# A change to a kernel

A Trainium2 kernel in Tile for eight cores. Each change is traced through the code before it is run; then its result is given, and at the end why.

## The inputs

From the reference program:

~~~python
kernel_name = 'mk_prb_d1_jaxref_r4_dbcecd'
_drawn_inputs = setup_float32
def setup_float32(seed: int=0):
    np.random.seed(seed)
    _w = jnp.asarray
    def _L0_attn_setup():
        import jax, jax.numpy as jnp
        import numpy as np
        B, L, D_IN, D_OUT, H, WIN = (1, 512, 256, 256, 16, 64)
        D_H = D_OUT // H
        key = jax.random.key(0)
        ks = jax.random.split(key, 5)
        s = 0.02
        return {'x': jax.random.normal(ks[0], (B, L, D_IN), dtype=jnp.float32), 'Wq': jax.random.normal(ks[1], (D_IN, D_OUT), dtype=jnp.float32) * s, 'Wk': jax.random.normal(ks[2], (D_IN, D_OUT), dtype=jnp.float32) * s, 'Wv': jax.random.normal(ks[3], (D_IN, D_OUT), dtype=jnp.float32) * s, 'Wo': jax.random.normal(ks[4], (D_OUT, D_IN), dtype=jnp.float32) * s}
    _L0_attn_in = _L0_attn_setup()
    def _L0_ffn_setup():
        import jax, jax.numpy as jnp
        import numpy as np
        EPS = 1e-06
        LN_EPS = 1e-05
        def _absmean_core(W):
            gamma = jnp.mean(jnp.abs(W)) + EPS
            Ws = W / gamma
            Wq = jnp.sign(Ws) * jnp.minimum(jnp.round(jnp.abs(Ws)), 1.0)
            return (Wq, gamma)
        @jax.custom_vjp
        def absmean(W):
            return _absmean_core(W)[0]
        def _absmean_fwd(W):
            Wq, gamma = _absmean_core(W)
            return (Wq, gamma)
        def _absmean_bwd(gamma, g):
            return (g / gamma,)
        absmean.defvjp(_absmean_fwd, _absmean_bwd)
        def layernorm(x, w, b, eps=LN_EPS):
            mu = jnp.mean(x, axis=-1, keepdims=True)
            var = jnp.mean((x - mu) ** 2, axis=-1, keepdims=True)
            return (x - mu) * jax.lax.rsqrt(var + eps) * w + b
        key = jax.random.key(0)
        k1, k2, k3 = jax.random.split(key, 3)
        d, h = (256, 1024)
        B, T = (8, 512)
        return {'x': jax.random.normal(k1, (B, T, d), jnp.float32), 'W_fc': jax.random.normal(k2, (h, d), jnp.float32), 'ln_w': jnp.ones((h,), jnp.float32), 'ln_b': jnp.zeros((h,), jnp.float32), 'W_proj': jax.random.normal(k3, (d, h), jnp.float32)}
    _L0_ffn_in = _L0_ffn_setup()
    _d = {'L0_attn_x': _L0_attn_in['x'], 'L0_attn_Wq': _L0_attn_in['Wq'], 'L0_attn_Wk': _L0_attn_in['Wk'], 'L0_attn_Wv': _L0_attn_in['Wv'], 'L0_attn_Wo': _L0_attn_in['Wo'], 'L0_ffn_W_fc': _L0_ffn_in['W_fc'], 'L0_ffn_ln_w': _L0_ffn_in['ln_w'], 'L0_ffn_ln_b': _L0_ffn_in['ln_b'], 'L0_ffn_W_proj': _L0_ffn_in['W_proj']}
    _x0 = _d['L0_attn_x']
    _d['L0_attn_x'] = jax.random.normal(jax.random.fold_in(jax.random.key(0), 1), (8, 512, 256), dtype=_x0.dtype)
    del _x0
    return _d
def setup_float32(seed=0):
    import zlib
    import numpy as np
    out = dict(_drawn_inputs(seed))
    spreads = {'L0_ffn_ln_w': (1.0, 0.2), 'L0_ffn_ln_b': (0.0, 0.1)}
    factors = {'L0_attn_Wq': 8.0, 'L0_attn_Wk': 8.0, 'L0_attn_Wv': 8.0, 'L0_attn_Wo': 8.0}
    for name, (base, spread) in spreads.items():
        noise = np.random.default_rng([zlib.crc32(name.encode()), seed]).standard_normal(out[name].shape)
        drawn = base * np.exp(spread * noise) if base else spread * noise
        out[name] = jnp.asarray(drawn.astype(out[name].dtype))
    for name, factor in factors.items():
        out[name] = (out[name] * factor).astype(out[name].dtype)
    return out
def setup_inputs():
    return {k: jnp.asarray(v).astype(jnp.bfloat16) for k, v in setup_float32(0).items()}
~~~

## The kernel

This version passes the check below.

~~~python
import concourse.bass as bass
import concourse.tile as tile
from concourse import mybir
from concourse.libnrt import (
    PhysicalAddress,
    get_dma_mask_from_physical,
    logical_to_physical_core_id,
)
FP32 = mybir.dt.float32
BF16 = mybir.dt.bfloat16
ALU = mybir.AluOpType
ACTF = mybir.ActivationFunctionType
ENG = mybir.EngineType
ALL8 = ("core_a", "core_b", "hbm")
CHIP = [list(range(8))]
LO, HI = 1e-33, 1e33
def input_shard_spec():
    return {
        "L0_attn_x": (ALL8, None, None),
        "L0_ffn_W_fc": (ALL8, None),
        "L0_ffn_W_proj": (None, ALL8),
        "L0_ffn_ln_w": (ALL8,),
        "L0_ffn_ln_b": (ALL8,),
    }
def _root_of(arm):
    r = arm.logical % 8
    return logical_to_physical_core_id(arm.logical - r, arm.node_id_4, trn_type="TRN2")
def kernel(tc, ins, outs):
    nc = tc.nc
    out = outs[0]
    x = ins["L0_attn_x"]
    with (
        tc.sbuf_pool(name="const", bufs=1) as cp,
        tc.sbuf_pool(name="big", bufs=1) as bp,
        tc.sbuf_pool(name="work", bufs=4) as wp,
        tc.psum_pool(name="psc", bufs=2) as psc,
        tc.psum_pool(name="pmm", bufs=2) as pmm,
        tc.psum_pool(name="ppc", bufs=2) as ppc,
        tc.manual_schedule(engines={ENG.PE, ENG.Activation, ENG.DVE, ENG.Pool, ENG.SP}),
    ):
        x_sb = bp.tile([128, 4, 256], BF16, name="x_sb")
        xv = x[0].rearrange("(t p) d -> p t d", p=128)
        wfc = bp.tile([128, 256], BF16, name="wfc")
        wpj = bp.tile([128, 2, 128], BF16, name="wpj")
        W = {n: bp.tile([128, 2, 256], BF16, name=n) for n in ("Wq", "Wk", "Wv", "Wo")}
        lw2 = cp.tile([128, 2], BF16, name="lw2")
        def load_w(e, n):
            e.dma_start(out=W[n][:], in_=ins["L0_attn_" + n][:, :].rearrange("(c p) n -> p c n", p=128))
        nc.sync.dma_start(out=x_sb[:, 0:2], in_=xv[:, 0:2])
        nc.scalar.dma_start(out=x_sb[:, 2:4], in_=xv[:, 2:4])
        nc.sync.dma_start(out=wfc[:], in_=ins["L0_ffn_W_fc"][:, :])
        nc.scalar.dma_start(out=wpj[:], in_=ins["L0_ffn_W_proj"][:, :].rearrange("(c p) h -> p c h", p=128))
        load_w(nc.sync, "Wq")
        load_w(nc.sync, "Wk")
        load_w(nc.sync, "Wv")
        nc.sync.dma_start(out=lw2[:, 0:1], in_=ins["L0_ffn_ln_w"][:].unsqueeze(1))
        nc.sync.dma_start(out=lw2[:, 1:2], in_=ins["L0_ffn_ln_b"][:].unsqueeze(1))
        load_w(nc.sync, "Wo")
        wz = cp.tile([128, 512], BF16, name="wz")
        nc.vector.memset(wz[:], 0.0)
        ones = cp.tile([128, 128], BF16, name="ones")
        nc.vector.memset(ones[:], 1.0)
        zm = cp.tile([128, 64], BF16, name="zm")
        nc.vector.memset(zm[:], -20.0)
        hm_a = cp.tile([128, 2, 4], FP32, name="hm_a")
        nc.vector.memset(hm_a[:], 0.25)
        onesf = cp.tile([128, 128], FP32, name="onesf")
        nc.vector.memset(onesf[:], 1.0)
        eps5 = cp.tile([128, 1], FP32, name="eps5")
        nc.vector.memset(eps5[:], 1e-5)
        xnT = bp.tile([128, 2, 512], BF16, name="xnT")
        kT = bp.tile([128, 2, 576], BF16, name="kT")
        nc.vector.memset(kT[:, :, 0:64], 0.0)
        vt = bp.tile([128, 4, 2, 16, 17], BF16, name="vt")
        nc.vector.memset(vt[:, :, 1, :, 16:17], 1.0)
        nc.vector.memset(vt[0:64, 0, 0], 0.0)
        MW = 520
        mine = bp.tile([128, MW], BF16, name="mine")
        nc.vector.memset(mine[:, 512:MW], 1.0 / 1024)
        inv = cp.tile([128, 1], BF16, name="inv")
        nc.vector.memset(inv[:], 1.0 / 1024)
        tot1 = bp.tile([128, 2], FP32, name="tot1")
        tot8 = bp.tile([128, 8, 2], FP32, name="tot8")
        every = bp.tile([128, 8, MW], BF16, name="every")
        recv = [bp.tile([128, 8, 256], BF16, name=f"recv{t}") for t in range(4)]
        mhalf = cp.tile([128, 4], FP32, name="mhalf")
        nc.gpsimd.memset(mhalf[:], -0.5)
        ident = cp.tile([128, 128], BF16, name="ident")
        nc.gpsimd.affine_select(out=ident[:], in_=ones[:], pattern=[[-1, 128]], compare_op=ALU.is_equal,
                                fill=0.0, base=0, channel_multiplier=1)
        hm_b = cp.tile([128, 2, 4], FP32, name="hm_b")
        nc.gpsimd.affine_select(out=hm_b[:], in_=hm_a[:], pattern=[[-64, 2], [-16, 4]], compare_op=ALU.is_ge,
                                fill=0.0, base=0, channel_multiplier=1)
        hm_c = cp.tile([128, 2, 4], FP32, name="hm_c")
        nc.gpsimd.affine_select(out=hm_c[:], in_=hm_b[:], pattern=[[64, 2], [16, 4]], compare_op=ALU.is_ge,
                                fill=0.0, base=15, channel_multiplier=-1)
        mkT = cp.tile([128, 128], BF16, name="mkT")
        for r in range(2):
            p = slice(64 * r, 64 * r + 64)
            nc.gpsimd.affine_select(out=mkT[p, 0:64], in_=zm[p, :], pattern=[[1, 64]], compare_op=ALU.is_ge,
                                    fill=-1e30, base=-1, channel_multiplier=-1)
            nc.gpsimd.affine_select(out=mkT[p, 64:128], in_=zm[p, :], pattern=[[-1, 64]], compare_op=ALU.is_ge,
                                    fill=-1e30, base=0, channel_multiplier=1)
        with tc.collective(replica_groups=CHIP, shared_outs=[tot8[:], every[:]] + [r_[:, 1:8] for r_ in recv], sems=6) as cc:
            junkp = psc.tile([128, 2, 512], FP32, name="junkp", tag="sc")
            for k in range(8):
                nc.tensor.matmul(junkp[:, k % 2], ones[:], wz[:], start=True, stop=True)
            st = wp.tile([128, 4, 6], FP32, name="st")
            mv = wp.tile([128, 4, 2], FP32, name="mv")
            rs = wp.tile([128, 4], FP32, name="rs")
            ve = wp.tile([128, 4], FP32, name="ve")
            xn = bp.tile([128, 4, 256], BF16, name="xn")
            hm = cp.tile([128, 4], FP32, name="hm")
            id2 = cp.tile([128, 64], BF16, name="id2")
            asum = wp.tile([128, 2], FP32, name="asum")
            junk = wp.tile([128, 256], BF16, name="junk")
            junk2 = wp.tile([128, 256], BF16, name="junk2")
            def bn(t):
                nc.vector.bn_stats(st[:, t], x_sb[:, t])
            def ag(t):
                nc.vector.bn_aggr(mv[:, t], st[:, t])
            def rstd(t):
                nc.vector.tensor_scalar(ve[:, t:t + 1], mv[:, t, 1:2], 1e-5, None, ALU.add)
                nc.gpsimd.tensor_tensor(rs[:, t:t + 1], ve[:, t:t + 1], mhalf[:, 0:1], ALU.pow)
            def xnorm(t):
                nc.vector.tensor_scalar(xn[:, t], x_sb[:, t], mv[:, t, 0:1], rs[:, t:t + 1], ALU.subtract, ALU.mult)
            def xtr(t, pool, tag):
                pxt = pool.tile([128, 2, 128], BF16, name="pxt", tag=tag)
                for c in range(2):
                    nc.tensor.transpose(pxt[:, c], xn[:, t, c * 128:(c + 1) * 128], ident[:])
                return pxt
            def xev(t, pxt):
                nc.scalar.copy(xnT[:, :, 128 * t:128 * t + 128], pxt[:])
            nc.scalar.activation(junk[:], wfc[:], ACTF.Abs, accum_out=asum[:, 0:1])
            nc.scalar.activation(junk2[:], wpj[:].rearrange("p c h -> p (c h)"), ACTF.Abs, accum_out=asum[:, 1:2])
            nc.vector.tensor_tensor(hm[:], hm_c[:, 0], hm_c[:, 1], ALU.add)
            nc.vector.tensor_tensor(id2[:], ident[:, 0:64], ident[:, 64:128], ALU.add)
            bn(0)
            ag(0)
            rstd(0)
            bn(1)
            ag(1)
            rstd(1)
            bn(2)
            xnorm(0)
            xnorm(1)
            bn(3)
            ag(2)
            rstd(2)
            ag(3)
            rstd(3)
            px0 = xtr(0, pmm, "mm")
            px1 = xtr(1, pmm, "mm")
            xev(0, px0)
            xev(1, px1)
            ptot = psc.tile([128, 2], FP32, name="ptot", tag="sc")
            nc.tensor.matmul(ptot[:], onesf[:], asum[:], start=True, stop=True)
            nc.vector.tensor_copy(tot1[:], ptot[:])
            xnorm(2)
            xnorm(3)
            inc = cc.remote_dma_broadcast_einops(tot8[:], tot1[:], remote_sem=cc.sems[0], repeat="R p f -> S p R f")
            cc.wait_inc(cc.sems[0], inc, acquire=[tot8[:]])
            qm = bp.tile([128, 2, 8, 4, 64], BF16, name="qm")
            qT = bp.tile([128, 2, 512], BF16, name="qT")
            def proj_mm(w, hf, pool, tag):
                pq = pool.tile([128, 2, 256], FP32, name="p" + w, tag=tag)
                for g in range(2):
                    for c in range(2):
                        nc.tensor.matmul(pq[:, g], W[w][:, c, g * 128:(g + 1) * 128],
                                         xnT[:, c, 256 * hf:256 * hf + 256], start=c == 0, stop=c == 1)
                return pq
            def q_evac(pq, hf):
                nc.scalar.copy(qT[:, :, 256 * hf:256 * hf + 256], pq[:])
            def k_evac(pq, hf):
                nc.scalar.copy(kT[:, :, 64 + 256 * hf:320 + 256 * hf], pq[:])
            def q_mask(hf, heads=(0, 1, 2, 3)):
                for i in heads:
                    nc.vector.tensor_scalar(qm[:, :, 4 * hf:4 * hf + 4, i, :],
                                            qT[:, :, 256 * hf:256 * hf + 256].rearrange("p g (b q) -> p g b q", q=64),
                                            hm[:, i:i + 1], None, ALU.mult)
            def v_mm(hf, pool, tag):
                pv = pool.tile([128, 2, 256], FP32, name="pv", tag=tag)
                for u in range(2):
                    t = 2 * hf + u
                    for c in range(2):
                        nc.tensor.matmul(pv[:, u], xnT[:, c, 128 * t:128 * t + 128], W["Wv"][:, c, :], start=c == 0, stop=c == 1)
                return pv
            def v_evac(pv, hf):
                ts = slice(2 * hf, 2 * hf + 2)
                (nc.vector.tensor_copy if hf else nc.scalar.copy)(vt[:, ts, 1, :, 0:16], pv[:].rearrange("p u (h d) -> p u h d", d=16))
                n = 2 - hf
                nc.sync.dma_start(out=vt[64:128, ts, 0], in_=vt[0:64, ts, 1])
                nc.sync.dma_start(out=vt[0:64, 2 * hf + 1:2 * hf + 1 + n, 0], in_=vt[64:128, 2 * hf:2 * hf + n, 1])
            def scores(n):
                t, g = divmod(n, 2)
                ps = psc.tile([128, 2, 4, 2, 64], FP32, name="ps", tag="sc")
                rows = [slice(0, 64), slice(64, 128)]
                for r in range(2):
                    nc.tensor.matmul(ps[:, r].rearrange("p i b q -> p (i b q)"), mkT[rows[r], :],
                                     id2[rows[r], :].unsqueeze(1).to_broadcast([64, 8, 64]),
                                     start=True, stop=False, tile_position=(64 * r, 0))
                for bb in range(2):
                    b = 2 * t + bb
                    for r in range(2):
                        nc.tensor.matmul(ps[:, r, :, bb, :], kT[rows[r], g, 64 * b:64 * b + 128], qm[rows[r], g, b],
                                         start=False, stop=bb == 1, tile_position=(64 * r, 0))
                return ps
            def expo(ps):
                pr = wp.tile([128, 8, 128], BF16, name="pr")
                nc.scalar.activation(pr[:].rearrange("p h q -> p (h q)"), ps[:].rearrange("p r i b q -> p (r i b q)"), ACTF.Exp)
                return pr
            pcs_ = {}
            def pvmm(n, pr):
                t, g = divmod(n, 2)
                if g == 0:
                    pcs_[t] = ppc.tile([128, 2, 8, 17], FP32, name="pc", tag="pc")
                pc = pcs_[t]
                for h in range(8):
                    for bb in range(2):
                        nc.tensor.matmul(pc[64 * bb:64 * bb + 64, g, h, :], pr[:, h, 64 * bb:64 * bb + 64],
                                         vt[:, t, bb, g * 8 + h, :], start=True, stop=True, tile_position=(0, 64 * bb))
            cxs = {}
            cT = bp.tile([128, 4, 2, 128], BF16, name="cT")
            base = bp.tile([128, 4, 256], FP32, name="base")
            base2 = bp.tile([128, 4, 256], FP32, name="base2")
            xb = bp.tile([128, 2, 256], FP32, name="xb")
            rd = bp.tile([128, 4, 2, 8], FP32, name="rd")
            def norm(t):
                pc = pcs_[t]
                cx = wp.tile([128, 2, 8, 16], BF16, name="cx")
                nc.vector.reciprocal(rd[:, t], pc[:, :, :, 16])
                nc.vector.tensor_tensor(cx[:], pc[:, :, :, 0:16], rd[:, t].unsqueeze(3).to_broadcast([128, 2, 8, 16]), ALU.mult)
                cxs[t] = cx
            def ctr(t):
                pt = pmm.tile([128, 2, 128], BF16, name="pt", tag="mm")
                for g in range(2):
                    nc.tensor.transpose(pt[:, g], cxs[t][:, g].rearrange("p h d -> p (h d)"), ident[:])
                nc.vector.tensor_copy(cT[:, t], pt[:])
            def wo(t):
                po = pmm.tile([128, 256], FP32, name="po", tag="mm")
                for c in range(2):
                    nc.tensor.matmul(po[:], cT[:, t, c], W["Wo"][:, c, :], start=c == 0, stop=c == 1)
                if t < 2:
                    nc.vector.tensor_tensor(base[:, t], po[:], x_sb[:, t], ALU.add)
                else:
                    nc.vector.tensor_tensor(base2[:, t], po[:], xb[:, t - 2], ALU.add)
            th = wp.tile([128, 2], FP32, name="th")
            nth = wp.tile([128, 2], FP32, name="nth")
            tern = {}
            ws = (wfc[:], wpj[:].rearrange("p c h -> p (c h)"))
            def thresholds():
                nc.vector.tensor_reduce(th[:], tot8[:].rearrange("p r f -> p f r"), mybir.AxisListType.X, ALU.add)
                nc.vector.tensor_scalar(nth[:], th[:], -0.5 / 262144.0, -0.5e-6, ALU.mult, ALU.add)
                nc.vector.tensor_scalar(th[:], th[:], 0.5 / 262144.0, 0.5e-6, ALU.mult, ALU.add)
            def ternary(i):
                tb = wp.tile([128, 256], BF16, name="tb")
                nc.vector.tensor_scalar(tb[:], ws[i], nth[:, i:i + 1], None, ALU.is_lt)
                tern[i] = bp.tile([128, 256], BF16, name=f"tern{i}")
                nc.vector.scalar_tensor_tensor(tern[i][:], ws[i], th[:, i:i + 1], tb[:], ALU.is_gt, ALU.subtract)
            tpT = bp.tile([128, 2, 128], BF16, name="tpT")
            pr = {}
            pq0 = proj_mm("Wq", 0, ppc, "pc")
            pk0 = proj_mm("Wk", 0, ppc, "pc")
            pv0 = v_mm(0, psc, "sc")
            q_evac(pq0, 0)
            k_evac(pk0, 0)
            px2 = xtr(2, pmm, "mm")
            px3 = xtr(3, pmm, "mm")
            q_mask(0)
            xev(2, px2)
            xev(3, px3)
            v_evac(pv0, 0)
            def unit(n):
                pr[n] = expo(scores(n))
            unit(0)
            thresholds()
            ternary(1)
            ternary(0)
            unit(1)
            pv1 = v_mm(1, pmm, "mm")
            pq1 = proj_mm("Wq", 1, ppc, "pc")
            pk1 = proj_mm("Wk", 1, ppc, "pc")
            q_evac(pq1, 1)
            k_evac(pk1, 1)
            pw = pmm.tile([128, 4, 128], BF16, name="pw", tag="mm")
            for i, k in enumerate((1, 0)):
                for c in range(2):
                    nc.tensor.transpose(pw[:, 2 * i + c], tern[k][:, c * 128:(c + 1) * 128], ident[:])
            v_evac(pv1, 1)
            nc.vector.tensor_copy(tpT[:], pw[:, 0:2])
            nc.vector.tensor_copy(mine[:, 0:256], pw[:, 2:4].rearrange("p a b -> p (a b)"))
            nc.vector.tensor_scalar(mine[:, 256:512], tpT[:].rearrange("p a b -> p (a b)"), lw2[:, 0:1], None, ALU.mult)
            q_mask(1, (0,))
            unit(2)
            pbp = pmm.tile([128, 2, 2], FP32, name="pbp", tag="mm")
            for c in range(2):
                nc.tensor.matmul(pbp[:, :, c], tpT[:, c], lw2[:], start=True, stop=True)
            nc.vector.tensor_copy(mine[:, 513:517], pbp[:].rearrange("p a c -> p (a c)"))
            nc.vector.tensor_tensor(mine[:, 517:519], pbp[:, 0], mine[:, 513:515], ALU.subtract)
            inc = cc.remote_dma_broadcast_einops(every[:], mine[:], remote_sem=cc.sems[1], repeat="R p f -> S p R f")
            cc.wait_inc(cc.sems[1], inc, acquire=[every[:]])
            q_mask(1, (1, 2, 3))
            unit(3)
            pvmm(0, pr[0])
            pvmm(1, pr[1])
            norm(0)
            unit(4)
            unit(5)
            pvmm(2, pr[2])
            pvmm(3, pr[3])
            ctr(0)
            norm(1)
            unit(6)
            unit(7)
            pvmm(4, pr[4])
            pvmm(5, pr[5])
            flag = wp.tile([1, 1], mybir.dt.int32, name="flag")
            def guard():
                rdf = rd[:].rearrange("p t g h -> p (t g h)")
                cl = wp.tile([128, 64], FP32, name="cl")
                nc.vector.tensor_scalar(cl[:], rdf, LO, HI, ALU.max, ALU.min)
                eq = wp.tile([128, 64], FP32, name="eq")
                cnt = wp.tile([128, 1], FP32, name="cnt")
                nc.vector.scalar_tensor_tensor(eq[:], cl[:], 1.0, rdf, ALU.mult, ALU.is_equal, accum_out=cnt[:])
                return cnt
            def guard_flag(cnt):
                pf = ppc.tile([1, 1], FP32, name="pf", tag="pc")
                nc.tensor.matmul(pf[:], cnt[:], onesf[:, 0:1], start=True, stop=True)
                nc.vector.tensor_copy(flag[:], pf[:])
            def guard_value():
                return nc.values_load(flag[:], engines=[ENG.PE, ENG.DVE, ENG.Pool], min_val=0, max_val=8192,
                                      skip_runtime_bounds_check_because="only compared with 8192, never an address")
            def exact():
                ebase = wp.tile([128, 1], FP32, name="ebase")
                fm = wp.tile([128, 4], FP32, name="fm")
                se = wp.tile([128, 8, 128], FP32, name="se")
                mx = wp.tile([128, 8], FP32, name="mx")
                ee = wp.tile([128, 8, 128], BF16, name="ee")
                pre = wp.tile([128, 8, 128], BF16, name="pre")
                cx = wp.tile([128, 2, 8, 16], BF16, name="cxe")
                qs = wp.tile([128, 2, 2, 4, 64], BF16, name="qs")
                ks = wp.tile([128, 2, 192], BF16, name="ks")
                vs = wp.tile([128, 2, 16, 17], BF16, name="vs")
                ct = wp.tile([128, 2, 128], BF16, name="ct")
                rows = [slice(0, 64), slice(64, 128)]
                fa = ppc.tile([128, 512], FP32, name="fa", tag="pc")
                pc = ppc.tile([128, 2, 8, 17], FP32, name="pce", tag="pc")
                sc4 = fa[:].rearrange("p (i k) -> p i k", k=128)
                tp8 = fa[:].bitcast(BF16).rearrange("p (h k) -> p h k", k=128)
                flat = "p h k -> p (h k)"
                sem = tc.alloc_semaphore("exact")
                over = tc.alloc_semaphore("exact_over")
                tiles = [ebase, fm, se, mx, ee, pre, cx, fa, pc, qs, ks, vs, ct, rd, base, base2, qm, kT, vt, id2, mkT, ident, W["Wo"], x_sb, bc]
                steps = [0]
                per_t = 34
                it = [None]
                def run(e, f, *a):
                    if steps[0] or it[0] is not None:
                        e.wait_ge(sem, steps[0] if it[0] is None else it[0] * per_t + steps[0])
                    f(*a).then_inc(sem, 1)
                    steps[0] += 1
                def vec(f, *a):
                    run(nc.vector, f, *a)
                def pe_scores(g, r):
                    for bb in range(2):
                        q = slice(64 * bb, 64 * bb + 64)
                        pos = (64 * r, 64 * bb)
                        nc.tensor.matmul(sc4[q], id2[rows[r], :], mkT[rows[r], :].unsqueeze(1).to_broadcast([64, 4, 128]),
                                         start=True, stop=False, tile_position=pos)
                        for i in range(4):
                            i_ = nc.tensor.matmul(sc4[q, i], qs[rows[r], g, bb, i],
                                                  ks[rows[r], g, 64 * bb:64 * bb + 128], start=False, stop=i == 3,
                                                  tile_position=pos)
                    return i_
                def pe_tr(srcs):
                    for h, s in enumerate(srcs):
                        i_ = nc.tensor.transpose(tp8[:, h], s, ident[:])
                    return i_
                def pe_pv(g):
                    for h in range(8):
                        for bb in range(2):
                            q = slice(64 * bb, 64 * bb + 64)
                            i_ = nc.tensor.matmul(pc[q, g, h, :], pre[:, h, q], vs[:, bb, g * 8 + h, :],
                                                  start=True, stop=True, tile_position=(0, 64 * bb))
                    return i_
                def pe_wo():
                    for c in range(2):
                        i_ = nc.tensor.matmul(fa[:, 0:256], ct[:, c], W["Wo"][:, c, :], start=c == 0, stop=c == 1)
                    return i_
                with tc.tile_critical(name="exact", done={(over, 1): tiles}):
                    run(nc.gpsimd, nc.gpsimd.memset, ebase[:], 2.718281828459045)
                    vec(nc.vector.memset, fm[:], 0.0)
                    vec(nc.vector.memset, fm[0:64, 0:1], -1e30)
                    with nc.Fori(0, 4, engines=[ENG.PE, ENG.DVE, ENG.Pool]) as t:
                        it[0] = t
                        first = steps[0]
                        one = bass.ds(t, 1)
                        vec(nc.vector.tensor_copy, qs[:], qm[:, :, bass.ds(2 * t, 2)])
                        vec(nc.vector.tensor_copy, ks[:], kT[:, :, bass.ds(128 * t, 192)])
                        vec(nc.vector.tensor_copy, vs[:], vt[:, one].squeeze(1))
                        for g in range(2):
                            for r in range(2):
                                run(nc.tensor, pe_scores, g, r)
                                vec(nc.vector.tensor_copy, se[:, 4 * r:4 * r + 4], sc4)
                            vec(nc.vector.tensor_scalar, se[:, :, 0:64], se[:, :, 0:64], fm[:, bass.ds(t, 1)], None, ALU.add)
                            vec(nc.vector.tensor_reduce, mx[:], se[:], mybir.AxisListType.X, ALU.max)
                            vec(nc.vector.tensor_tensor, se[:], se[:], mx[:].unsqueeze(2).to_broadcast([128, 8, 128]), ALU.subtract)
                            vec(nc.vector.tensor_scalar, se[:], se[:], -87.0, None, ALU.max)
                            run(nc.gpsimd, nc.gpsimd.tensor_tensor, ee[:].rearrange(flat), ebase[:].to_broadcast([128, 1024]),
                                se[:].rearrange(flat), ALU.pow)
                            run(nc.tensor, pe_tr, [ee[:, h] for h in range(8)])
                            vec(nc.vector.tensor_copy, pre[:], tp8)
                            run(nc.tensor, pe_pv, g)
                        rdt = rd[:, bass.ds(t, 1)].squeeze(1)
                        vec(nc.vector.reciprocal, rdt, pc[:, :, :, 16])
                        vec(nc.vector.tensor_tensor, cx[:], pc[:, :, :, 0:16], rdt.unsqueeze(3).to_broadcast([128, 2, 8, 16]), ALU.mult)
                        run(nc.tensor, pe_tr, [cx[:, k].rearrange("p h d -> p (h d)") for k in range(2)])
                        vec(nc.vector.tensor_copy, ct[:], tp8[:, 0:2])
                        run(nc.tensor, pe_wo)
                        vec(nc.vector.tensor_tensor, base[:, one].squeeze(1), fa[:, 0:256], x_sb[:, one].squeeze(1), ALU.add)
                        run(nc.gpsimd, nc.gpsimd.tensor_tensor, base2[:, one].squeeze(1), base[:, one].squeeze(1), bc[:, 0], ALU.add)
                        assert steps[0] - first == per_t, steps[0] - first
                    nc.gpsimd.wait_ge(sem, first + 4 * per_t)
                    nc.gpsimd.memset(ebase[:], 0.0).then_inc(over, 1)
            def ffn1(t):
                ph = psc.tile([128, 8, 128], FP32, name="ph", tag="sc")
                for j in range(8):
                    for c in range(2):
                        nc.tensor.matmul(ph[:, j], every[:, j, c * 128:(c + 1) * 128], xnT[:, c, 128 * t:128 * t + 128],
                                         start=c == 0, stop=c == 1)
                return ph
            def ffn1_half(t, k, pool, tag):
                ph = pool.tile([128, 4, 128], FP32, name="phh", tag=tag)
                for j in range(4):
                    for c in range(2):
                        nc.tensor.matmul(ph[:, j], every[:, 4 * k + j, c * 128:(c + 1) * 128],
                                         xnT[:, c, 128 * t:128 * t + 128], start=c == 0, stop=c == 1)
                return ph
            def gelu(ph):
                gT = wp.tile([128, 8, 128], BF16, name="gT")
                nc.scalar.activation(gT[:].rearrange("p j n -> p (j n)"), ph[:].rearrange("p j n -> p (j n)"), ACTF.Gelu)
                return gT
            def sq(gT):
                g2 = wp.tile([128, 8, 128], BF16, name="g2")
                nc.vector.tensor_tensor(g2[:], gT[:], gT[:], ALU.mult)
                return g2
            def addbias(t):
                if t < 2:
                    nc.gpsimd.tensor_tensor(base2[:, t], base[:, t], bc[:, 0], ALU.add)
                else:
                    nc.gpsimd.tensor_tensor(xb[:, t - 2], x_sb[:, t], bc[:, 0], ALU.add)
            def ffn2(gT, g2, pool=pmm, tag="mm"):
                pg = pool.tile([128, 258], FP32, name="pg", tag=tag)
                for j in range(8):
                    nc.tensor.matmul(pg[:, 0:257], gT[:, j], every[:, j, 256:513], start=j == 0, stop=j == 7)
                for j in range(8):
                    nc.tensor.matmul(pg[:, 257:258], g2[:, j], inv[:], start=j == 0, stop=j == 7)
                return pg[:, 0:256], pg[:, 256:257], pg[:, 257:258]
            def moments(gT, g2):
                pm = ppc.tile([128, 2], FP32, name="pm", tag="pc")
                for k, g_ in enumerate((gT, g2)):
                    for j in range(8):
                        nc.tensor.matmul(pm[:, k:k + 1], g_[:, j], inv[:], start=j == 0, stop=j == 7)
                return pm[:, 0:1], pm[:, 1:2]
            def main2_half(gT, k, pool, tag):
                pg = pool.tile([128, 128], FP32, name="pgh", tag=tag)
                for j in range(8):
                    nc.tensor.matmul(pg[:], gT[:, j], every[:, j, 256 + 128 * k:384 + 128 * k], start=j == 0, stop=j == 7)
                return pg[:]
            def main2(gT, pool=pmm, tag="mm"):
                pg = pool.tile([128, 256], FP32, name="pgm", tag=tag)
                for j in range(8):
                    nc.tensor.matmul(pg[:], gT[:, j], every[:, j, 256:512], start=j == 0, stop=j == 7)
                return pg[:]
            def var(mu, e2):
                m2 = wp.tile([128, 1], FP32, name="m2")
                nc.vector.scalar_tensor_tensor(m2[:], mu, mu, eps5[:], ALU.mult, ALU.subtract)
                va = wp.tile([128, 1], FP32, name="va")
                nc.vector.tensor_scalar(va[:], e2, m2[:], 1e-5, ALU.subtract, ALU.max)
                return va
            def rsq(va):
                rr = wp.tile([128, 1], FP32, name="rr")
                nc.gpsimd.tensor_tensor(rr[:], va[:], mhalf[:, 0:1], ALU.pow)
                return rr
            def stats(mu, e2):
                return rsq(var(mu, e2))
            def center(pg, mu):
                tm = wp.tile([128, 256], FP32, name="tm")
                nc.vector.scalar_tensor_tensor(tm[:], bc[:, 1], mu, pg, ALU.mult, ALU.add)
                return tm
            def fin(t, tm, rr):
                nc.vector.scalar_tensor_tensor(recv[t][:, 0], tm[:], rr[:], base2[:, t], ALU.mult, ALU.add)
            def exchange(tiles):
                tok = [slice(t * 128, (t + 1) * 128) for t in range(4)]
                for arm in tc.SwitchCoreId([ENG.Pool, ENG.SP], n=256):
                    r = arm.logical % 8
                    root = _root_of(arm)
                    if r:
                        pa_ = PhysicalAddress.from_phys(root, node_id=arm.node_id_4)
                        mask = get_dma_mask_from_physical(int(arm) % 128, root)
                        for t in tiles:
                            cc.remote_dma(recv[t][:, r], recv[t][:, 0], remote_sem=cc.sems[2 + t], pid=pa_.pnc,
                                          routing_id=pa_.rid, dma_engine_mask=mask)
                    else:
                        tot = 0
                        for k in range(1, 8):
                            ph_ = logical_to_physical_core_id(arm.logical + k, arm.node_id_4, trn_type="TRN2")
                            tot += bin(get_dma_mask_from_physical(ph_, root)).count("1")
                        for t in tiles:
                            cc.wait_inc(cc.sems[2 + t], tot, acquire=[recv[t][:, 1:8]])
                            nc.sync.dma_start(out=out[:, tok[t], :].rearrange("r p d -> p r d"), in_=recv[t][:])
            def sq_act(gT):
                g2 = wp.tile([128, 8, 128], BF16, name="g2")
                nc.scalar.activation(g2[:], gT[:], ACTF.Square)
                return g2
            def sq_both(gT):
                g2 = wp.tile([128, 8, 128], BF16, name="g2")
                nc.scalar.activation(g2[:, 0:3], gT[:, 0:3], ACTF.Square)
                nc.vector.tensor_tensor(g2[:, 3:8], gT[:, 3:8], gT[:, 3:8], ALU.mult)
                return g2
            bsum = wp.tile([128, 6], FP32, name="bsum")
            csc = wp.tile([128, 2], FP32, name="csc")
            b16 = wp.tile([128, 6], BF16, name="b16")
            bc = bp.tile([128, 2, 256], FP32, name="bc")
            gT = {}
            g2 = {}
            pg = {}
            mu = {}
            e2 = {}
            rr = {}
            tm = {}
            nc.vector.tensor_reduce(bsum[:], every[:, :, 513:519].rearrange("p r f -> p f r"), mybir.AxisListType.X, ALU.add)
            nc.vector.tensor_copy(b16[:, 0:2], bsum[:, 2:4])
            nc.vector.scalar_tensor_tensor(csc[:], bsum[:, 0:2], -1.0, bsum[:, 4:6], ALU.mult, ALU.subtract)
            nc.vector.tensor_copy(b16[:, 2:4], csc[:])
            nc.vector.tensor_tensor(b16[:, 4:6], csc[:], b16[:, 2:4], ALU.subtract)
            norm(2)
            wo(0)
            ctr(1)
            ph = ffn1(0)
            gT[0] = gelu(ph)
            pb = pmm.tile([128, 2, 256], FP32, name="pb", tag="mm")
            for c in range(2):
                nc.tensor.matmul(pb[:, 0, c * 128:(c + 1) * 128], b16[:, c:c + 1].to_broadcast([128, 128]), ident[:],
                                 start=True, stop=True)
            for c in range(2):
                for k in range(2):
                    nc.tensor.matmul(pb[:, 1, c * 128:(c + 1) * 128], b16[:, 2 + 2 * k + c:3 + 2 * k + c].to_broadcast([128, 128]),
                                     ident[:], start=k == 0, stop=k == 1)
            nc.vector.tensor_copy(bc[:], pb[:])
            addbias(2)
            addbias(3)
            addbias(0)
            pvmm(6, pr[6])
            pvmm(7, pr[7])
            norm(3)
            cnt = guard()
            wo(1)
            addbias(1)
            ph = ffn1(1)
            gT[1] = gelu(ph)
            guard_flag(cnt)
            ctr(2)
            ctr(3)
            g2[0] = sq(gT[0])
            pg[0], mu[0], e2[0] = ffn2(gT[0], g2[0], psc, "sc")
            g2[1] = sq_act(gT[1])
            va0 = var(mu[0], e2[0])
            wo(2)
            wo(3)
            good = guard_value()
            with tc.If(good != 8192, preferred_fallthrough_block=False):
                exact()
            rr[0] = rsq(va0)
            tm[0] = center(pg[0], mu[0])
            fin(0, tm[0], rr[0])
            ph = ffn1(2)
            gT[2] = gelu(ph)
            mu[1], e2[1] = moments(gT[1], g2[1])
            rr[1] = stats(mu[1], e2[1])
            pg[1] = main2(gT[1])
            pha = ffn1_half(3, 0, psc, "sc")
            phb = ffn1_half(3, 1, pmm, "mm")
            gT[3] = wp.tile([128, 8, 128], BF16, name="gT")
            g2[3] = wp.tile([128, 8, 128], BF16, name="g2")
            for k, p in enumerate((pha, phb)):
                nc.scalar.activation(gT[3][:, 4 * k:4 * k + 4], p[:], ACTF.Gelu)
            g2[2] = sq(gT[2])
            tm[1] = center(pg[1], mu[1])
            fin(1, tm[1], rr[1])
            exchange((0, 1))
            mu[2], e2[2] = moments(gT[2], g2[2])
            pg[2] = main2(gT[2])
            rr[2] = stats(mu[2], e2[2])
            nc.scalar.activation(g2[3][:, 4:8], gT[3][:, 4:8], ACTF.Square)
            nc.vector.tensor_tensor(g2[3][:, 0:4], gT[3][:, 0:4], gT[3][:, 0:4], ALU.mult)
            mu[3], e2[3] = moments(gT[3], g2[3])
            pga = main2_half(gT[3], 0, psc, "sc")
            pgb = main2_half(gT[3], 1, pmm, "mm")
            tm[2] = center(pg[2], mu[2])
            rr[3] = stats(mu[3], e2[3])
            fin(2, tm[2], rr[2])
            tmh = []
            for k, p in enumerate((pga, pgb)):
                h = slice(128 * k, 128 * k + 128)
                t_ = wp.tile([128, 128], FP32, name="tmh")
                nc.vector.scalar_tensor_tensor(t_[:], bc[:, 1, h], mu[3], p, ALU.mult, ALU.add)
                tmh.append((h, t_))
            for h, t_ in tmh:
                nc.vector.scalar_tensor_tensor(recv[3][:, 0, h], t_[:], rr[3][:], base2[:, 3, h], ALU.mult, ALU.add)
            exchange((2, 3))
~~~

## The check

Each version is built for the chip and then run in the instruction-level simulator with its race detector on. The run must end, and the outputs must be finite and agree with the reference within bounds. A version can fail by a data race, a semaphore race, a deadlock, NaN or inf, wrong values, a read of memory that it has not written, or a refusal by the build. The simulator fills memory that was never written with NaN and refuses most reads of bytes that still belong to an earlier tile. Tile gives a tile its slot at its first write; tiles of one tag take their slots in the order in which the code first writes them, while other ready work may be reordered; a deadlock over slots is found when the kernel is built.

## Change 1, to the kernel above

~~~diff
--- before.py
+++ after.py
@@ -108,7 +108,6 @@
             st = wp.tile([128, 4, 6], FP32, name="st")
             mv = wp.tile([128, 4, 2], FP32, name="mv")
             rs = wp.tile([128, 4], FP32, name="rs")
-            ve = wp.tile([128, 4], FP32, name="ve")
             xn = bp.tile([128, 4, 256], BF16, name="xn")
             hm = cp.tile([128, 4], FP32, name="hm")
             id2 = cp.tile([128, 64], BF16, name="id2")
@@ -120,17 +119,17 @@
             def ag(t):
                 nc.vector.bn_aggr(mv[:, t], st[:, t])
             def rstd(t):
-                nc.vector.tensor_scalar(ve[:, t:t + 1], mv[:, t, 1:2], 1e-5, None, ALU.add)
-                nc.gpsimd.tensor_tensor(rs[:, t:t + 1], ve[:, t:t + 1], mhalf[:, 0:1], ALU.pow)
+                nc.gpsimd.scalar_tensor_tensor(rs[:, t:t + 1], mv[:, t, 1:2], 1e-5, mhalf[:, 0:1], ALU.add, ALU.pow)
             def xnorm(t):
                 nc.vector.tensor_scalar(xn[:, t], x_sb[:, t], mv[:, t, 0:1], rs[:, t:t + 1], ALU.subtract, ALU.mult)
-            def xtr(t, pool, tag):
-                pxt = pool.tile([128, 2, 128], BF16, name="pxt", tag=tag)
-                for c in range(2):
-                    nc.tensor.transpose(pxt[:, c], xn[:, t, c * 128:(c + 1) * 128], ident[:])
+            def xtr(t, n=1):
+                pxt = pmm.tile([128, n, 2, 128], BF16, name="pxt", tag="mm")
+                for k in range(n):
+                    for c in range(2):
+                        nc.tensor.transpose(pxt[:, k, c], xn[:, t + k, c * 128:(c + 1) * 128], ident[:])
                 return pxt
-            def xev(t, pxt):
-                nc.scalar.copy(xnT[:, :, 128 * t:128 * t + 128], pxt[:])
+            def xev(t, pxt, n=1):
+                nc.scalar.copy(xnT[:, :, 128 * t:128 * (t + n)].rearrange("p c (k m) -> p k c m", m=128), pxt[:])
             nc.scalar.activation(junk[:], wfc[:], ACTF.Abs, accum_out=asum[:, 0:1])
             nc.scalar.activation(junk2[:], wpj[:].rearrange("p c h -> p (c h)"), ACTF.Abs, accum_out=asum[:, 1:2])
             nc.vector.tensor_tensor(hm[:], hm_c[:, 0], hm_c[:, 1], ALU.add)
@@ -143,19 +142,19 @@
             rstd(1)
             bn(2)
             xnorm(0)
-            xnorm(1)
-            bn(3)
             ag(2)
             rstd(2)
+            ptot = psc.tile([128, 2], FP32, name="ptot", tag="sc")
+            nc.tensor.matmul(ptot[:], onesf[:], asum[:], start=True, stop=True)
+            xnorm(1)
+            nc.vector.tensor_copy(tot1[:], ptot[:])
+            bn(3)
             ag(3)
             rstd(3)
-            px0 = xtr(0, pmm, "mm")
-            px1 = xtr(1, pmm, "mm")
+            px0 = xtr(0)
+            px1 = xtr(1)
             xev(0, px0)
             xev(1, px1)
-            ptot = psc.tile([128, 2], FP32, name="ptot", tag="sc")
-            nc.tensor.matmul(ptot[:], onesf[:], asum[:], start=True, stop=True)
-            nc.vector.tensor_copy(tot1[:], ptot[:])
             xnorm(2)
             xnorm(3)
             inc = cc.remote_dma_broadcast_einops(tot8[:], tot1[:], remote_sem=cc.sems[0], repeat="R p f -> S p R f")
@@ -261,14 +260,23 @@
             pr = {}
             pq0 = proj_mm("Wq", 0, ppc, "pc")
             pk0 = proj_mm("Wk", 0, ppc, "pc")
-            pv0 = v_mm(0, psc, "sc")
-            q_evac(pq0, 0)
+            pv0 = v_mm(0, pmm, "mm")
+            px2 = xtr(2, 2)
+            def first_mask(e, i):
+                src = pq0[:, :, 0:128].rearrange("p g (b q) -> p g b q", q=64)
+                if e is nc.scalar:
+                    e.activation(qm[:, :, 0:2, i, :], src, ACTF.Copy, scale=hm[:, i:i + 1])
+                else:
+                    e.tensor_scalar(qm[:, :, 0:2, i, :], src, hm[:, i:i + 1], None, ALU.mult)
+            first_mask(nc.scalar, 3)
+            for i in range(3):
+                first_mask(nc.vector, i)
             k_evac(pk0, 0)
-            px2 = xtr(2, pmm, "mm")
-            px3 = xtr(3, pmm, "mm")
-            q_mask(0)
-            xev(2, px2)
-            xev(3, px3)
+            nc.scalar.copy(qT[:, :, 128:256], pq0[:, :, 128:256])
+            xev(2, px2, 2)
+            for i in range(4):
+                nc.vector.tensor_scalar(qm[:, :, 2:4, i, :], qT[:, :, 128:256].rearrange("p g (b q) -> p g b q", q=64),
+                                        hm[:, i:i + 1], None, ALU.mult)
             v_evac(pv0, 0)
             def unit(n):
                 pr[n] = expo(scores(n))
~~~

### Trace

1. Hunks, in order.
   - Hunk 1 drops the tile `ve` (`wp`, 16 bytes per partition).
   - Hunk 2, `rstd`: a DVE add and a Pool pow become one `nc.gpsimd.scalar_tensor_tensor` on `mv`, `mhalf`, `rs`.
   - Hunk 2, `xtr`/`xev`: they take a tile count `n`, always use `pmm` tag "mm", with `pxt` of `[128, n, 2, 128]` BF16.
   - Hunk 3 moves the `ptot` matmul and its copy to `tot1` ahead of the first transposes, and moves `xnorm(1)` and `bn(3)` later on DVE.
   - Hunk 4 moves `pv0` from `psc` "sc" to `pmm` "mm", joins `px2` and `px3` into one tile, fills `qm` blocks 0 and 1 directly from `pq0` on ACT and DVE, and writes only columns 128:256 of `qT` for half 0.

2. `ve`. Its only users were the two old lines of `rstd`, both replaced. `exact()` lists its tiles by name and `ve` is not among them. No dangling name remains.

3. `rstd`. The new line is `scalar_tensor_tensor(rs[:, t:t + 1], mv[:, t, 1:2], 1e-5, mhalf[:, 0:1], ALU.add, ALU.pow)`. The argument order agrees with the DVE call `scalar_tensor_tensor(m2[:], mu, mu, eps5[:], ...)`: out, in0, scalar, in1, op0, op1. The value is (var + 1e-5) ** -0.5, as before.
   Are the operands legal for Pool? `mv`, `mhalf` and `rs` are all FP32 tiles in SBUF pools, so the Trainium skill's bar on GpSimd touching PSUM is not met. Pool already runs `ALU.pow` with the same exponent in the old line. Whether the builder takes this opcode on Pool is something the Trainium skill does not say. That stays open as a small risk.
   Writers: `ag(t)` on DVE writes `mv[:, t]` before `rstd(t)` in each call sequence, and `mhalf` is a Pool memset near the top. All operands start at partition 0 and each core reads its own partitions. Tile orders DVE before Pool through `mv`, and Pool before DVE through `rs`.

4. `xtr` and `xev` with n = 1. `pxt[:, 0, c]` receives the transpose of `xn[:, t, c*128:...]`. `xev(0)` writes `xnT[:, :, 0:128]` viewed as `p k c m` with k = 1: shape [128,1,2,128], equal to `pxt[:]`. For t = 1 the slice is 128:256. Correct.
   With n = 2, t = 2: the slice is 128*2 : 128*4 = 256:512. The view has k step 128, c step 512, m step 1. Element (k, c, m) lands at chunk c, token 256 + 128k + m, and the source is the transpose of `xn[:, 2 + k, chunk c]`. Correct, with no dimension swapped.
   Bank: 2*2*128 BF16 is 1024 bytes, inside 2 KiB. Each transpose output is 128 contiguous 2-byte elements starting on a multiple of 256 bytes. Every pair is therefore an aligned word, the case in which the Trainium skill says each element lands at its own address. A transpose clears the bank's bits but not its data, so four in one bank do no harm.

5. Hunk 3 order. DVE now runs `bn(2)`, `xnorm(0)`, `ag(2)`, the `ptot` copy after `xnorm(1)`, `bn(3)`, `ag(3)`, `xnorm(2)`, `xnorm(3)`. `xnorm(1)` needs `rs` column 1, produced by `rstd(1)` on Pool, which depends on `ag(1)`. `bn(3)` precedes `ag(3)`, which precedes `rstd(3)` and `xnorm(3)`.
   Could the earlier `ptot` close a cycle? PE waits for `asum`, written by two ACT activations traced before any `xev`. These need only `wfc` and `wpj`, loaded by DMA. The DVE copy waits for that matmul. Nothing on ACT before `asum` waits on PE or on this part of DVE. No cycle.
   `tot1` is still written before the broadcast that reads it.

6. Tag "sc", two slots. First writes now run `junkp`, `ptot`, `ps` of `unit(0)`, `ps` of `unit(1)`, and so on; `pv0` is gone from between. `ps0` takes `junkp`'s slot, freed when its eight matmuls end. `ps1` takes `ptot`'s slot, freed by the `tot1` copy. Both releases come earlier on their engines. No wait points backwards.

7. Tag "mm", two slots: `px0`, `px1`, `pv0`, `px2`, `pv1`, `pw`, `pbp`.
   - `pv0` waits for `xev(0)`. `proj_mm`, earlier on PE, already needs that data.
   - `px2` waits for `xev(1)` and for `xnorm(2)` and `xnorm(3)`, which precede the masks on DVE.
   - `pv1` waits for `xev(2, px2, 2)`, which ACT runs before `v_evac(pv0, 0)`. ACT up to it runs `first_mask(nc.scalar, 3)`, `k_evac`, the `qT` copy and `xev(2, px2, 2)`. These need `pq0`, `pk0`, `px2` and the DVE masks, all fed by PE work before `scores(0)`, and `hm`, a DVE add of `hm_c`.
   - `pw` waits for `v_evac(pv0, 0)`; `pbp` waits for `v_evac(pv1, 1)` on DVE.
   `unit(0)` and `unit(1)` sit on PE between `px2` and `pv1` and need only "sc". No cycle.
   Size: `pv0` is 2*256*4 = 2048 bytes, one bank, the size `pv1` already takes in this tag. Its two groups (u = 0, then u = 1) run one after the other, so u = 1's start cannot disturb an unfinished sum.

8. `first_mask`. `pq0[:, :, 0:128]` as `p g (b q)` with q = 64 has shape [128,2,2,64], and `qm[:, :, 0:2, i, :]` has the same. ACT covers i = 3 and DVE covers 0, 1, 2. The later loop covers blocks 2:4 for all four i from `qT[:, :, 128:256]`. Together they fill blocks 0..3; `q_mask(1, ...)` fills 4..7 as before.
   Does anything still read `qT[:, :, 0:128]`, now unwritten? The readers are the new loop (128:256) and `q_mask` with hf = 1 (256:512). `q_mask(0)` was removed and `exact()` reads `qm`. Nothing reads it.
   ACT operand: `ACTF.Copy` with `scale=hm[:, i:i + 1]`, an FP32 [128,1] tile. The Trainium skill's page on activation tables says bias and scale may be immediates or per-partition SBUF pointers. It also notes that Copy has its own operand handling without giving a bar on a pointer scale. No bias is passed. Legal on that showing.
   Values: multiplication by 0.25 or 0 commutes with BF16 rounding barring subnormals, so `qm` hardly changes.

9. PSUM collision on `pq0`: ACT and DVE both read this one bank. The Trainium skill's PSUM page says two engines reading one bank and quadrant collide too. Is the pair ordered? Both go through the same tile, and Tile serializes any same-bank pair of two engines within a tensor, so the ACT mask precedes the DVE masks, and they precede the ACT `qT` copy. That order agrees with each engine's program order. Closed. `pk0` is another slot in `ppc`, so its evacuation meets no reader of `pq0`.

10. `scores(0)` reads `qm` blocks 0 and 1 and `kT` up to column 192; `k_evac` writes 64:320 and the memset covers 0:64. `scores(2)` reads blocks 2 and 3, written by the loop on DVE well before `unit(2)`. `pq1` reuses `pk0`'s slot after `k_evac`, and `pk1` reuses `pq0`'s slot after the masks and the `qT` copy. `vt` still gets its DMA copies from `v_evac`.

11. Weighing. Shapes, coverage, slots and orders close. The riskiest new access is the shared read of `pq0` by ACT and DVE, closed by Tile's same-bank ordering on the tile allocated in `pq0 = proj_mm("Wq", 0, ppc, "pc")`. What remains is a possible refusal of `scalar_tensor_tensor` on Pool, on which nothing printed speaks. The forecast is a pass.

Verdict before the run: it passes the check (chance of passing: 84 in 100).

### Result

The version was refused by the build.

~~~text
ValueError: I-209: Engine Pool is invalid for TensorScalarPtr instruction. Must be DVE. A scalar_tensor_tensor runs only on the Vector engine (DVE), and the compiler refuses the program. Use nc.vector.scalar_tensor_tensor
~~~

## Trying a fix

I-209 says that engine Pool is invalid for the TensorScalarPtr instruction and that a `scalar_tensor_tensor` runs only on DVE. The one such call on Pool is the line the change put into `rstd`, `nc.gpsimd.scalar_tensor_tensor(rs[:, t:t + 1], mv[:, t, 1:2], 1e-5, mhalf[:, 0:1], ALU.add, ALU.pow)`; every other one is on `nc.vector`. The trace left this open in steps 3 and 11. It is the opcode on that engine that is refused, so the operands do not matter. A repair that keeps the change's aim, the add off DVE, can compute (var + 1e-5) ** -0.5 on Pool with an accepted instruction. Pool already runs `tensor_tensor` with `ALU.add` in `addbias` and with `ALU.pow` in `rsq`. `eps5` holds 1e-5. Moving the call to DVE, as the message proposes, would undo that aim.

~~~diff
--- before.py
+++ after.py
@@ -109,4 +109,5 @@
             mv = wp.tile([128, 4, 2], FP32, name="mv")
             rs = wp.tile([128, 4], FP32, name="rs")
+            ve = wp.tile([128, 4], FP32, name="ve")
             xn = bp.tile([128, 4, 256], BF16, name="xn")
             hm = cp.tile([128, 4], FP32, name="hm")
@@ -120,5 +121,6 @@
                 nc.vector.bn_aggr(mv[:, t], st[:, t])
             def rstd(t):
-                nc.gpsimd.scalar_tensor_tensor(rs[:, t:t + 1], mv[:, t, 1:2], 1e-5, mhalf[:, 0:1], ALU.add, ALU.pow)
+                nc.gpsimd.tensor_tensor(ve[:, t:t + 1], mv[:, t, 1:2], eps5[:], ALU.add)
+                nc.gpsimd.tensor_tensor(rs[:, t:t + 1], ve[:, t:t + 1], mhalf[:, 0:1], ALU.pow)
             def xnorm(t):
                 nc.vector.tensor_scalar(xn[:, t], x_sb[:, t], mv[:, t, 0:1], rs[:, t:t + 1], ALU.subtract, ALU.mult)
~~~

Both Pool lines now use an instruction and ALU operations that the passing kernel already runs there, all on FP32 tiles in SBUF. `eps5` is filled before `rstd`, and Tile orders the add before the pow through `ve`, whose 16 bytes per partition the passing kernel also held. The build stopped at the first fault, so the ACT `Copy` with a pointer scale and the joined transposes are still untried. Their shapes, slots and orders close on paper, so a pass is likely. Chance of passing: 86 in 100.

The patched version passed the check.

The pass confirms that the refused instruction was the only fault this check finds, and that the change's other hunks build and agree with the reference; the patched version was not run on a chip. The patch cures the fault for the check and keeps the add off DVE. It gives up the single fused instruction and the removal of `ve`.

## Why change 1 failed

The deciding rule is about the opcode and the engine: a `scalar_tensor_tensor` runs only on the Vector engine. It comes from the build's message. The skill pages' bar on GpSimd touching PSUM plays no part. Before the change, `rstd` kept to it by doing the add as `nc.vector.tensor_scalar` and giving Pool only a `tensor_tensor`.

On a chip. The build refuses this version, so no program exists and nothing reaches a chip.

The trace in hindsight. Step 3 went wrong. It quoted the faulty line, checked memory space, dtype and argument order, then noted that Pool "already runs `ALU.pow` with the same exponent" and left the opcode as "a small risk". A legal ALU operation in `tensor_tensor` was allowed to weigh for a different instruction. Step 11 named the refusal and weighed it down to a pass.

The code before the change gave a hint, not a proof. `var`, `center`, `fin`, `ternary` and `guard` all use `nc.vector.scalar_tensor_tensor`, while Pool's compute calls are only `memset`, `affine_select` and `tensor_tensor`. `var` and `rsq` even split DVE arithmetic from a Pool pow, as the old `rstd` did.

The order of first writes in step 7 holds, and the patched version keeps it.

To carry over. When a change moves or fuses work into an instruction kind that its engine runs nowhere else in the kernel, check that the engine takes that instruction, apart from its operands and ALU operations; `scalar_tensor_tensor` is Vector engine only.
